# Selection between the windowed and the general edge path on all five engines of a two-layer GNN kernel

A Trainium2 kernel in raw Bass, reviewed for correctness before it was run.

## The reference

~~~python
import numpy as np
import jax
import jax.numpy as jnp
def _softmax(x, axis=-1):
    return jax.nn.softmax(x, axis=axis)
def _gelu(x):
    return jax.nn.gelu(x, approximate=True)
def _silu(x):
    return jax.nn.silu(x)
def _sigmoid(x):
    return jax.nn.sigmoid(x)
def _layernorm(x, axis=-1, eps=1e-05):
    m = jnp.mean(x, axis=axis, keepdims=True)
    v = jnp.var(x, axis=axis, keepdims=True)
    return (x - m) / jnp.sqrt(v + eps)
def _scatter_add(tgt, idx, src, axis=0):
    return tgt.at[idx].add(src)
def _segment_sum(src, seg, n):
    return jax.ops.segment_sum(src, seg, n)
kernel_name = 'mk_gnn_resnorm_d2_gnn_r8_b1e5bc'
def setup_inputs(seed: int=0):
    np.random.seed(seed)
    _w = jnp.asarray
    def _rec_inputs():
        import jax
        import jax.numpy as jnp
        _gk = jax.random.key(seed)
        x = -0.000202 + 1 * jax.random.normal(jax.random.fold_in(_gk, 1), (6250, 128), jnp.float32)
        _s = jax.random.randint(jax.random.fold_in(_gk, 2), (50000,), 0, 6250, jnp.int32)
        _d = jax.random.randint(jax.random.fold_in(_gk, 3), (50000,), 0, 6250, jnp.int32)
        _loop = jnp.arange(6250, dtype=jnp.int32)
        src = jnp.concatenate([_s, _d, _loop])
        dst = jnp.concatenate([_d, _s, _loop])
        _o = jnp.argsort(dst, stable=True)
        src = src[_o]
        dst = dst[_o]
        edge_attr_64 = 0.000102155 + 1.00015 * jax.random.normal(jax.random.fold_in(_gk, 12), (106250, 64), jnp.float32)
        edge_weight = jax.random.uniform(jax.random.fold_in(_gk, 14), (106250,), jnp.float32, 0.0, 0.999999)
        return (x, src, dst, edge_attr_64, edge_weight)
    x, src, dst, edge_attr_64, edge_weight = _rec_inputs()
    def _L0_gnn_setup():
        import jax, jax.numpy as jnp
        import numpy as np
        N_NODES = 6250
        N_EDGES = 200000
        IN_CH = 128
        HEAD = 8
        OUT_CH = 16
        LEAKY_ALPHA = 0.3
        key = jax.random.key(seed)
        k1, k2, k3, k4, k5, k6 = jax.random.split(key, 6)
        x = jax.random.normal(k1, (N_NODES, IN_CH), dtype=jnp.float32)
        w1 = jax.random.normal(k2, (IN_CH, HEAD * OUT_CH), dtype=jnp.float32) * (1.0 / np.sqrt(IN_CH))
        w2 = jax.random.normal(k3, (IN_CH, HEAD * OUT_CH), dtype=jnp.float32) * (1.0 / np.sqrt(IN_CH))
        a = jax.random.normal(k4, (1, HEAD * OUT_CH), dtype=jnp.float32) * 0.1
        src = jax.random.randint(k5, (N_EDGES,), 0, N_NODES, dtype=jnp.int32)
        tgt = jax.random.randint(k6, (N_EDGES,), 0, N_NODES, dtype=jnp.int32)
        return {'x': x, 'w1': w1, 'w2': w2, 'a': a, 'src': src, 'tgt': tgt}
    _L0_gnn_all = _L0_gnn_setup()
    _L0_gnn_in = {k: v for k, v in _L0_gnn_all.items() if k in ('w1', 'w2', 'a')}
    del _L0_gnn_all
    def _L1_gnn_setup():
        import jax, jax.numpy as jnp
        import numpy as np
        N_NODES = 12500
        N_EDGES = 62500
        IN_CH = 128
        EDGE_CH = 64
        def _glorot(key, shape):
            fan_in, fan_out = (shape[0], shape[1])
            lim = (6.0 / (fan_in + fan_out)) ** 0.5
            return jax.random.uniform(key, shape, jnp.float32, -lim, lim)
        key = jax.random.key(seed)
        ks = jax.random.split(key, 14)
        x = jax.random.normal(ks[0], (N_NODES, IN_CH), jnp.float32)
        edge_index = jax.random.randint(ks[1], (2, N_EDGES), 0, N_NODES, jnp.int64)
        edge_attr = jax.random.normal(ks[2], (N_EDGES, EDGE_CH), jnp.float32)
        timestamps = jax.random.uniform(ks[3], (N_EDGES,), jnp.float32)
        We1 = _glorot(ks[4], (EDGE_CH, 2 * EDGE_CH))
        be1 = jnp.zeros((2 * EDGE_CH,), jnp.float32)
        We2 = _glorot(ks[5], (2 * EDGE_CH, IN_CH))
        be2 = jnp.zeros((IN_CH,), jnp.float32)
        Wt = _glorot(ks[6], (1, IN_CH))
        bt = jnp.zeros((IN_CH,), jnp.float32)
        Wn1 = _glorot(ks[7], (2 * IN_CH, IN_CH))
        bn1 = jnp.zeros((IN_CH,), jnp.float32)
        Wn2 = _glorot(ks[8], (IN_CH, IN_CH))
        bn2 = jnp.zeros((IN_CH,), jnp.float32)
        return {'x': x, 'edge_index': edge_index, 'edge_attr': edge_attr, 'timestamps': timestamps, 'We1': We1, 'be1': be1, 'We2': We2, 'be2': be2, 'Wt': Wt, 'bt': bt, 'Wn1': Wn1, 'bn1': bn1, 'Wn2': Wn2, 'bn2': bn2}
    _L1_gnn_all = _L1_gnn_setup()
    _L1_gnn_in = {k: v for k, v in _L1_gnn_all.items() if k in ('We1', 'be1', 'We2', 'be2', 'Wt', 'bt', 'Wn1', 'bn1', 'Wn2', 'bn2')}
    del _L1_gnn_all
    return {'x': x, 'src': src, 'dst': dst, 'edge_attr_64': edge_attr_64, 'edge_weight': edge_weight, 'L0_gnn_w1': _L0_gnn_in['w1'], 'L0_gnn_w2': _L0_gnn_in['w2'], 'L0_gnn_a': _L0_gnn_in['a'], 'L1_gnn_We1': _L1_gnn_in['We1'], 'L1_gnn_be1': _L1_gnn_in['be1'], 'L1_gnn_We2': _L1_gnn_in['We2'], 'L1_gnn_be2': _L1_gnn_in['be2'], 'L1_gnn_Wt': _L1_gnn_in['Wt'], 'L1_gnn_bt': _L1_gnn_in['bt'], 'L1_gnn_Wn1': _L1_gnn_in['Wn1'], 'L1_gnn_bn1': _L1_gnn_in['bn1'], 'L1_gnn_Wn2': _L1_gnn_in['Wn2'], 'L1_gnn_bn2': _L1_gnn_in['bn2']}
def reference(x, src, dst, edge_attr_64, edge_weight, L0_gnn_w1, L0_gnn_w2, L0_gnn_a, L1_gnn_We1, L1_gnn_be1, L1_gnn_We2, L1_gnn_be2, L1_gnn_Wt, L1_gnn_bt, L1_gnn_Wn1, L1_gnn_bn1, L1_gnn_Wn2, L1_gnn_bn2):
    import jax
    import jax.numpy as jnp
    def _L0_gnn_ref(x, w1, w2, a, src, tgt):
        import jax, jax.numpy as jnp
        import numpy as np
        N_NODES = 6250
        N_EDGES = 200000
        IN_CH = 128
        HEAD = 8
        OUT_CH = 16
        LEAKY_ALPHA = 0.3
        hi = x[src] @ w1
        hj = x[tgt] @ w2
        e = jax.nn.leaky_relu(hi + hj, negative_slope=LEAKY_ALPHA)
        e = e * a
        logits = e.reshape(-1, HEAD, OUT_CH).sum(axis=-1)
        seg_max = jax.ops.segment_max(logits, tgt, num_segments=N_NODES)
        seg_max = jnp.where(jnp.isfinite(seg_max), seg_max, 0.0)
        exp = jnp.exp(logits - seg_max[tgt])
        seg_sum = jax.ops.segment_sum(exp, tgt, num_segments=N_NODES)
        attn = exp / seg_sum[tgt]
        msg = hi.reshape(-1, HEAD, OUT_CH) * attn[:, :, None]
        out = jax.ops.segment_sum(msg, tgt, num_segments=N_NODES)
        return out.reshape(N_NODES, HEAD * OUT_CH)
    def _L1_gnn_ref(x, edge_index, edge_attr, timestamps, We1, be1, We2, be2, Wt, bt, Wn1, bn1, Wn2, bn2):
        import jax, jax.numpy as jnp
        import numpy as np
        N_NODES = 12500
        N_EDGES = 62500
        IN_CH = 128
        EDGE_CH = 64
        def _glorot(key, shape):
            fan_in, fan_out = (shape[0], shape[1])
            lim = (6.0 / (fan_in + fan_out)) ** 0.5
            return jax.random.uniform(key, shape, jnp.float32, -lim, lim)
        ts = timestamps[:, None]
        ef = jax.nn.relu(edge_attr @ We1 + be1) @ We2 + be2
        tw = jax.nn.sigmoid(ts @ Wt + bt)
        ef = ef * tw
        row, col = (edge_index[0], edge_index[1])
        combined = jnp.concatenate([x[row], ef], axis=1)
        msg = jax.nn.relu(combined @ Wn1 + bn1) @ Wn2 + bn2
        out = jax.ops.segment_sum(msg, col, num_segments=x.shape[0])
        return out + x
    edge_index = jnp.stack([src, dst])
    x = _layernorm(x + _L0_gnn_ref(x, L0_gnn_w1, L0_gnn_w2, L0_gnn_a, src, dst), axis=-1)
    x = _layernorm(x + _L1_gnn_ref(x, edge_index, edge_attr_64, edge_weight, L1_gnn_We1, L1_gnn_be1, L1_gnn_We2, L1_gnn_be2, L1_gnn_Wt, L1_gnn_bt, L1_gnn_Wn1, L1_gnn_bn1, L1_gnn_Wn2, L1_gnn_bn2), axis=-1)
    return x
_drawn_inputs = setup_inputs
def setup_inputs(seed=0):
    import zlib
    import numpy as np
    out = dict(_drawn_inputs(seed))
    spreads = {'L1_gnn_be1': (0.0, 0.369),
     'L1_gnn_be2': (0.0, 0.1),
     'L1_gnn_bt': (0.0, 0.735),
     'L1_gnn_bn1': (0.0, 0.1),
     'L1_gnn_bn2': (0.0, 0.1)}
    factors = {'edge_weight': 8.0, 'L0_gnn_w2': 11.285, 'L1_gnn_Wt': 7.94}
    for name, (base, spread) in spreads.items():
        noise = np.random.default_rng([zlib.crc32(name.encode()), seed]).standard_normal(out[name].shape)
        drawn = base * np.exp(spread * noise) if base else spread * noise
        out[name] = jnp.asarray(drawn.astype(out[name].dtype))
    for name, factor in factors.items():
        out[name] = (out[name] * factor).astype(out[name].dtype)
    return out
~~~

## The kernel before

This version passed the check below.

Parts that the change does not touch are left out, as marked.

~~~python
from contextlib import ExitStack
import concourse.bass as bass
from concourse import mybir
ALU = mybir.AluOpType
ACT = mybir.ActivationFunctionType
F32 = mybir.dt.float32
BF16 = mybir.dt.bfloat16
I32 = mybir.dt.int32
AX = mybir.AxisListType
P = 128
C = 128
NODES = 6250
EDGES = 106250
HEADS = 8
HC = C // HEADS
DC = HEADS + 1
EC = 64
NB = -(-NODES // P)
NCH = 7
NC = NB // NCH
QE = 512
NQ = -(-EDGES // QE)
QP = NQ // 2
TAIL = EDGES - (NQ - 1) * QE
GQ, GT = 3, 12
NG = -(-NQ // GQ)
RG = 4
LASTQ = NQ - (NG - 1) * GQ
W = 64
NP = 6400
HALO = 2
BT = GT + 2 * HALO
NO_NODE = 30000
BIG = float(2 ** 100)
EPS = 1e-5
NT = -(-EDGES // P)
UB = 4
NU = NB // UB
HR = 3
RB = 4
# ... lines 41 to 48 left out
def build(nc, x, src, dst, attr, ew, w1, w2, a, We1, be1, We2, be2, Wt, bt, Wn1, bn1, Wn2, bn2,
          hi_d, y_d, rel_d, scan_d, max_d, sum_d, agg_d, out):
    with ExitStack() as ctx:
        def sb(name, shape, dt=F32):
            return ctx.enter_context(nc.sbuf_tensor(name, shape, dt))
        def sem(name):
            return ctx.enter_context(nc.semaphore(name))
        T = sb("T", [P, 2 * NB, 3, C], BF16)
        acc = sb("acc", [P, 2, NP])
        L = sb("L", [P, RG, BT * HEADS])
        G = sb("G", [P, RG, GT * C])
# ... lines 60 to 63 left out
        V = sb("V", [P, GQ, QE])
        E = sb("E", [P, GQ, QE])
# ... lines 66 to 72 left out
        XM = sb("XM", [P, P])
        EXT = sb("EXT", [P, P])
        EXs = sb("EXs", [P, GT, DC])
        R64 = sb("R64", [P, NQ * 4])
        IDX = sb("IDX", [P, NQ * 4], I32)
# ... lines 78 to 103 left out
        TF = T[:, :, :, :].rearrange("p b k c -> p (b k c)").bitcast(F32)
# ... lines 105 to 112 left out
        DR = V[0:QP, 0:2, :]
        DS = oh2[0:QP, 0:2 * QE].rearrange("p (k e) -> p k e", k=2)
# ... lines 115 to 122 left out
        count = link[:, 0:NB]
        unusual = sb("unusual", [1, 1], I32)
        odd = sb("odd", [P, 4])
        halves = Dbc[:, :, :].rearrange("p s e -> p (s e)").bitcast(F32)
# ... lines 127 to 129 left out
        LG = acc[:, :, :].rearrange("p k n -> p (k n)")
# ... lines 131 to 135 left out
        LB = msg[:, 0:HEADS * P].rearrange("p (h e) -> p h e", h=HEADS)
        LM = E[:, 0:2, :].rearrange("p k e -> p (k e)").rearrange("p (h e) -> p h e", h=HEADS)
# ... lines 138 to 142 left out
        CW = NCH * C
# ... lines 144 to 162 left out
        ps = [ctx.enter_context(nc.psum_tensor(f"ps{i}", [P, 512], F32)) for i in range(8)]
# ... lines 164 to 286 left out
        def _(sp):
            sp.dma_start(W12[:, 0:C], w1).then_inc(s_w, 16)
            sp.dma_start(W12[:, C:2 * C], w2).then_inc(s_w, 16)
            FB = NB - 1
# ... lines 291 to 322 left out
                                 hiS[:, r, :, :]).then_inc(s_hw[r], 16)
            sp.wait_ge(s_hic, NU + 1)
            sp.dma_start(hi_d[(NB - 1) * P:NB * P, :], hiS[:, 0, 0, :]).then_inc(s_hw[0], 16)
            sp.wait_ge(s_p, 1)
            H0 = HALO * P
            sp.dma_start(scan_d[0:H0].rearrange("(p e) -> p e", e=P), front).then_inc(s_sw, 16)
            sp.dma_start(scan_d[H0 + NQ * QE:H0 + NQ * QE + 16 * P].rearrange("(p e) -> p e", e=P),
                         back).then_inc(s_sw, 16)
            for k in range(2):
                at = k * QP * QE
                sp.dma_start(scan_d[H0 + at:H0 + at + QP * QE].rearrange("(p e) -> p e", e=QE),
                             DS[:, k, :]).then_inc(s_sw, 16)
                sp.dma_start(rel_d[at:at + QP * QE].rearrange("(p e) -> p e", e=QE),
                             D128[:, k, :]).then_inc(s_sw, 16)
            for b0, b1, units in ((0, 4 * UB, 4), (4 * UB, 8 * UB, 8), (8 * UB, NB, NU + 1)):
                sp.wait_ge(s_h3, units)
                sp.dma_start(T[0:W, 2 * b0 + 1:2 * b1:2, :, :], T[W:P, 2 * b0:2 * b1:2, :, :]).then_inc(s_odd, 16)
                first = max(b0 - 1, 0)
                sp.dma_start(T[W:P, 2 * first + 1:2 * b1 - 1:2, :, :],
                             T[0:W, 2 * first + 2:2 * b1:2, :, :]).then_inc(s_odd, 16)
            sp.wait_ge(s_sw, 16 * 6)
            sp.wait_ge(s_flag, 1)
            with sp.If(sp.value_load(unusual[0:1, 0:1], min_val=0, max_val=4 * P) > 0):
                sp.wait_ge(s_pre["fill"], 1)
                sp.wait_ge(s_zero, 2)
                sp.dma_start(max_d.rearrange("(p b) h -> p (b h)", p=P), msg[:, 0:NB * HEADS]
                             ).then_inc(s_pre["tables"], 16)
                sp.dma_start(sum_d.rearrange("(p b) c -> p (b c)", p=P), LG[:, 0:NB * (C + DC)]
                             ).then_inc(s_pre["tables"], 16)
                sp.wait_ge(s_2["turn"], NT + 1)
                with sp.Fori(0, NB) as b:
                    sp.wait_ge(s_2["back"], b + 1)
                    passed(sp, "sp")
                    sp.dma_start(oldR, sum_d[bass.ds(b * P, P), :]).then_inc(s_2["loaded"], 16)
                sp.wait_ge(s_2["back"], NB + 1)
            with sp.Else():
                def step(g, s, n):
                    f = stage(g, 0)
                    if f is not None:
                        need(sp, s_ohT, GQ * (f - RG + 1))
                        cnt = quads(f) * QE
                        sp.dma_start(Dbc[:, s, 0:cnt],
                                     rel_d[bass.ds(f * (GQ * QE), cnt)].rearrange("(o e) -> o e", o=1)
                                     .to_broadcast([P, cnt])).then_inc(s_db[s], 16)
                        need(sp, s_lx, f - RG + 1)
                        passed(sp, "sp")
                        sp.dma_start(Dsc[:, s, :], bass.AP(scan_d.tensor, f * (GT * P), [[P, BT], [1, P + 1]])
                                     ).then_inc(s_ds[s], 16)
                run_steps(sp, step)
                sp.wait_ge(s_acc, 2 * NQ)
            def load_x(c):
                if c >= NC:
                    return
                need(sp, s_m["xs"], c - 1)
                b1 = min((c + 1) * NCH, FB)
                if b1 < (c + 1) * NCH:
                    sp.dma_start(xc[c % 2][0:NODES - FB * P, NCH - 1, :], x[FB * P:NODES, :]).then_inc(s_mx[c % 2], 16)
                sp.dma_start(xc[c % 2][:, 0:b1 - c * NCH, :],
                             x[c * CW:b1 * P, :].rearrange("(b p) c -> p b c", p=P)).then_inc(s_mx[c % 2], 16)
            load_x(0)
            load_x(1)
            for c in range(NC):
                load_x(c + 2)
                sp.wait_ge(s_m["ys"], c + 1)
                sp.dma_start(y_d[c * CW:(c + 1) * CW, :].rearrange("(b p) c -> p b c", p=P),
                             yS[c % 2]).then_inc(s_yw[c % 2], 16)
            with sp.If(sp.value_load(unusual[0:1, 0:1], min_val=0, max_val=4 * P) > 0):
                sp.wait_ge(s_m["cl"], 1)
                sp.dma_start(agg_d.rearrange("(p b) c -> p (b c)", p=P), accH[:, 0:NB * C]
                             ).then_inc(s_3["table"], 16)
                def load_tile(t, n):
                    sp.wait_ge(s_3["turn"], t + 1)
                    passed(sp, "sp")
                    sp.dma_start(at0[0:n, :], attr[bass.ds(t * P, n), :]).then_inc(s_3["at"], 16)
                    sp.dma_start(ew0[:, 0:n], ew[bass.ds(t * P, n)].rearrange("(o e) -> o e", o=1)
                                 .to_broadcast([P, n])).then_inc(s_3["ew"], 16)
                with sp.Fori(0, NT - 1) as t:
                    load_tile(t, P)
                load_tile(NT - 1, EDGES - (NT - 1) * P)
                sp.wait_ge(s_3["turn"], NT + 1)
                with sp.Fori(0, NB) as b:
                    sp.wait_ge(s_3["back"], b + 1)
                    passed(sp, "sp")
                    sp.dma_start(oldR[:, 0:C], agg_d[bass.ds(b * P, P), :]).then_inc(s_3["loaded"], 16)
            with sp.Else():
                def load(q, r, last=False):
                    need(sp, s_b["at"], q - RB + 1)
                    need(sp, s_b["tw"], q - RB + 1)
                    if not last:
# ... lines 412 to 442 left out
        def _(pool):
            pool.memset(ident[:, :], 0.0).then_inc(s_c2, 1)
            pool.memset(down[:, :], 0.0).then_inc(s_c2, 1)
            pool.memset(up[:, :], 0.0).then_inc(s_c2, 1)
            pool.memset(Aw[:, :], 1.0).then_inc(s_c2, 1)
            pool.memset(X16[:, :], 1.0).then_inc(s_c2, 1)
            pool.iota(iotaI[:, :], [[1, W]], base=0, channel_multiplier=0).then_inc(s_c2, 1)
            pool.iota(pI[:, :], [[1, 1]], base=0, channel_multiplier=1).then_inc(s_c2, 1)
            pool.wait_ge(s_c2, 7)
            for m, off in ((ident, 0), (down, HEADS), (up, -HEADS)):
                pool.affine_select(out=m[:, :], in_=m[:, :], compare_op=ALU.not_equal, fill=1.0, base=off,
                                   pattern=[[-1, P]], channel_multiplier=1).then_inc(s_c, 1)
            pool.affine_select(out=Aw[:, :], in_=Aw[:, :], compare_op=ALU.is_ge, fill=0.0, base=0,
                               pattern=[[-HC, HEADS]], channel_multiplier=1).then_inc(s_c2, 1)
            pool.affine_select(out=X16[:, :], in_=X16[:, :], compare_op=ALU.is_ge, fill=0.0, base=0,
                               pattern=[[1, P]], channel_multiplier=-HEADS).then_inc(s_c2, 1)
            pool.wait_ge(s_c2, 9)
            pool.affine_select(out=X16[:, :], in_=X16[:, :], compare_op=ALU.is_ge, fill=0.0, base=HEADS - 1,
                               pattern=[[-1, P]], channel_multiplier=HEADS).then_inc(s_c, 1)
            pool.affine_select(out=Aw[:, :], in_=Aw[:, :], compare_op=ALU.is_ge, fill=0.0, base=HC - 1,
                               pattern=[[HC, HEADS]], channel_multiplier=-1).then_inc(s_c, 1)
            pool.wait_ge(s_flag, 1)
            for i in range(HR):
                pool.wait_ge(s_hw[i], 16 * (NU // HR + (i == 0)))
            pool.wait_ge(s_etc, 4)
            with pool.If(pool.value_load(unusual[0:1, 0:1], min_val=0, max_val=4 * P) > 0):
                def gathered(row, table, k, done):
                    pool.indirect_dma_start(out=row, out_offset=None, in_=table,
                                            in_offset=bass.IndirectOffsetOnAxis(ap=idx[:, 0, k:k + 1], axis=0)
                                            ).then_inc(done, 16)
                def scattered(row, table, done):
                    pool.indirect_dma_start(out=table, out_offset=bass.IndirectOffsetOnAxis(ap=idx[:, 0, 1:2], axis=0),
                                            in_=row, in_offset=None).then_inc(done, 16)
                pool.wait_ge(s_pre["tables"], 32)
                pool.wait_ge(s_pre["rows"], 1)
                pool.sem_inc(s_1["turn"], 1)
                with pool.Fori(0, NT) as t:
                    pool.wait_ge(s_1["idx"], t + 1)
                    passed(pool, "pool")
                    gathered(hiT, hi_d[:, :], 0, s_1["rows"])
                    gathered(xR, x[:, :], 2, s_1["rows"])
                    gathered(mOld, max_d[:, :], 1, s_1["rows"])
                    pool.wait_ge(s_1["new"], t + 1)
                    passed(pool, "pool")
                    scattered(mNew, max_d[:, :], s_1["stored"])
                    pool.wait_ge(s_1["stored"], 16 * (t + 1))
                    pool.sem_inc(s_1["turn"], 1)
                pool.sem_inc(s_2["turn"], 1)
# ... lines 491 to 494 left out
                    gathered(mOld, max_d[:, :], 1, s_2["rows"])
                    gathered(oldR, sum_d[:, :], 1, s_2["rows"])
                    pool.wait_ge(s_2["new"], t + 1)
                    passed(pool, "pool")
                    scattered(newR, sum_d[:, :], s_2["stored"])
                    pool.wait_ge(s_2["stored"], 16 * (t + 1))
                    pool.sem_inc(s_2["turn"], 1)
            with pool.Else():
                def step(g, s, n):
                    f = stage(g, 0)
                    if f is None:
                        return
                    pool.wait_ge(s_idx, f + 1)
                    need(pool, s_msg, f - RG + 1)
                    passed(pool, "pool")
                    for t in range(quads(f) * 4):
                        pool.indirect_dma_start(
                            out=G[:, s, t * C:(t + 1) * C], out_offset=None, in_=hi_d[:, :],
                            in_offset=bass.IndirectOffsetOnAxis(ap=idx[:, s, t:t + 1], axis=0)).then_inc(s_g[s][t // 4], 16)
                run_steps(pool, step)
            pool.wait_ge(s_yw[0], 16 * ((NC + 1) // 2))
            pool.wait_ge(s_yw[1], 16 * (NC // 2))
            with pool.If(pool.value_load(unusual[0:1, 0:1], min_val=0, max_val=4 * P) > 0):
                def gathered(row, table, k):
                    pool.indirect_dma_start(out=row, out_offset=None, in_=table,
                                            in_offset=bass.IndirectOffsetOnAxis(ap=idx[:, 0, k:k + 1], axis=0)
                                            ).then_inc(s_3["rows"], 16)
                pool.wait_ge(s_3["table"], 16)
                pool.sem_inc(s_3["turn"], 1)
                with pool.Fori(0, NT) as t:
                    pool.wait_ge(s_3["idx"], t + 1)
                    passed(pool, "pool")
                    gathered(hiT, y_d[:, :], 0)
                    gathered(oldR[:, 0:C], agg_d[:, :], 1)
                    pool.wait_ge(s_3["new"], t + 1)
                    passed(pool, "pool")
                    pool.indirect_dma_start(out=agg_d[:, :], out_offset=bass.IndirectOffsetOnAxis(ap=idx[:, 0, 1:2], axis=0),
                                            in_=newR[:, 0:C], in_offset=None).then_inc(s_3["stored"], 16)
                    pool.wait_ge(s_3["stored"], 16 * (t + 1))
                    pool.sem_inc(s_3["turn"], 1)
            with pool.Else():
                def gather_y(q, r):
                    pool.wait_ge(s_b["idx"], q + 1)
                    need(pool, s_b["zs"], q - RB + 1)
                    passed(pool, "pool")
# ... lines 540 to 548 left out
        HJ = [ps[5], ps[0], ps[1], ps[2]]
        U = ps[0:3]
# ... lines 551 to 553 left out
        def _(act):
# ... lines 555 to 573 left out
            act.wait_ge(s_etc, 4)
            for f in range(RG):
                stage_idx(f, f)
            def second_part(unit, r, blocks=UB):
                act.wait_ge(s_hr, unit + 1)
                act.activation(unit_of(unit, 1, blocks), hjr[:, r, 0:blocks, :], ACT.Copy).then_inc(s_h2, 1)
            def first_part(unit, r, blocks=UB):
                act.wait_ge(s_hh, unit + 1)
                act.activation(unit_of(unit, 0, blocks), HJ[r][:, 0:blocks * C].rearrange("p (b c) -> p b c", b=blocks),
                               ACT.Copy).then_inc(s_h1, 1)
            for r in range(4):
                first_part(r, r)
                if r:
                    second_part(r - 1, r - 1)
            with act.Fori(1, NU // 4) as k:
                for r in range(4):
                    first_part(4 * k + r, r)
                    second_part(4 * k + r - 1, (r - 1) % 4)
            first_part(NU, 0, 1)
            second_part(NU - 1, 3)
            second_part(NU, 0, 1)
            act.wait_ge(s_flag, 1)
            with act.If(act.value_load(unusual[0:1, 0:1], min_val=0, max_val=4 * P) > 0):
                def stage_rows(t, lists, done):
                    for k, rows in enumerate(lists):
                        ins = act.activation(idx[:, 0, k:k + 1], rows[:, bass.ds(t, 1)], ACT.Copy)
                    ins.then_inc(done, 1)
                with act.Fori(0, NT) as t:
                    act.wait_ge(s_1["turn"], t + 1)
                    stage_rows(t, (IDX, DSTi, DSTx), s_1["idx"])
                    act.wait_ge(s_1["xt"], t + 1)
                    act.activation(xRT, ps[0][:, 0:P], ACT.Copy).then_inc(s_1["xc"], 1)
                    act.wait_ge(s_1["u"], t + 1)
                    act.activation(u3, ps[2][:, 0:P], ACT.Copy, scale=0.3).then_inc(s_1["v"], 1)
                    act.wait_ge(s_1["log"], t + 1)
                    act.activation(LG[:, bass.ds(t * HEADS, HEADS)], ps[3][:, 0:HEADS], ACT.Copy).then_inc(s_1["lc"], 1)
                with act.Fori(0, NT) as t:
                    act.wait_ge(s_2["turn"], t + 1)
                    stage_rows(t, (IDX, DSTi), s_2["idx"])
                    act.wait_ge(s_2["less"], t + 1)
                    act.activation(R[:, C + 1:C + DC], less, ACT.Exp).then_inc(s_2["ex"], 1)
            with act.Else():
                def step(g, s, n):
                    f, b, p = stage(g, 0), stage(g, 1), stage(g, 2)
                    nq = quads(f) if f is not None else 0
# ... lines 619 to 654 left out
                        act.wait_ge(s_xm, b + 1)
                        need(act, s_ext, b)
                        act.activation(EXT[:, :], XM[:, :], ACT.Exp).then_inc(s_exp, 1)
                run_steps(act, step)
            def scale_rows(c, S, src_x, dst_x):
                act.wait_ge(S["nm"], c + 1)
                for i in range(NCH):
                    ins = act.activation(dst_x[:, i, :], src_x[:, i, :], ACT.Identity,
                                         bias=nm[:, c % 2, i:i + 1], scale=rs[:, c % 2, i:i + 1])
                ins.then_inc(S["x1"], 1)
            def deviation(c, S):
                act.wait_ge(S["ve"], c + 1)
                act.activation(sd[:, c % 2, :], ve[:, c % 2, :], ACT.Sqrt).then_inc(S["sd"], 1)
            for c in range(NC + 1):
                if c >= 1:
                    act.wait_ge(s_m["xT"], c)
                    need(act, s_m["y"], c - 1)
                    act.activation(x1T[:, 0:512], ps[2][:, :], ACT.Copy).then_inc(s_m["xTc"], 1)
                    act.activation(x1T[:, 512:CW], ps[3][:, 0:CW - 512], ACT.Copy).then_inc(s_m["xTc"], 1)
                if c < NC:
                    deviation(c, s_m)
                    scale_rows(c, s_m, xs[c % 2], X1[:, c * NCH:(c + 1) * NCH, :])
            with act.If(act.value_load(unusual[0:1, 0:1], min_val=0, max_val=4 * P) > 0):
                with act.Fori(0, NT) as t:
                    act.wait_ge(s_3["turn"], t + 1)
                    act.activation(idx[:, 0, 0:1], IDX[:, bass.ds(t, 1)], ACT.Copy)
                    act.activation(idx[:, 0, 1:2], DSTi[:, bass.ds(t, 1)], ACT.Copy).then_inc(s_3["idx"], 1)
                    act.wait_ge(s_3["h1"], t + 1)
                    act.activation(r1T, ps[2][:, 0:P], ACT.Relu, bias=cols[:, 1:2]).then_inc(s_3["r1"], 1)
                    act.wait_ge(s_3["ew"], 16 * (t + 1))
                    act.activation(twT, ew0, ACT.Sigmoid, bias=cols[:, 4:5], scale=cols[:, 3:4]).then_inc(s_3["tw"], 1)
                    act.wait_ge(s_3["zs"], t + 1)
                    act.activation(hR, zR, ACT.Relu).then_inc(s_3["h"], 1)
            with act.Else():
                def stage_b(q, r):
                    act.activation(idx[:, r, 0:4], IDX[:, bass.ds(q * 4, 4)], ACT.Copy).then_inc(s_b["idx"], 1)
                for q in range(RB):
                    stage_b(q, q)
                def edge(q, r, k):
                    z, e, h = later(q, 3), later(q, 2), later(q, 1)
                    if e is not None:
                        rr, kk = slot(r, k, 2)
                        act.wait_ge(s_ew[rr], 16 * (kk + 1))
                        need(act, s_b["efs"], e)
                        act.activation(twS, ewB[:, rr, :], ACT.Sigmoid, bias=cols[:, 4:5],
# ... lines 700 to 716 left out
        def _(dve):
# ... lines 718 to 760 left out
            dve.wait_ge(s_odd_s, 1)
            dve.tensor_copy(unusual[:, :], ps[5][0:1, 0:1]).then_inc(s_flag, 1)
            for i in range(4):
                lst, k = i // 2, i % 2
# ... lines 765 to 775 left out
                dve.tensor_tensor(hjr[:, r, 0:blocks, :], hj, unit_of(unit, 0, blocks),
                                  ALU.subtract).then_inc(s_hr, 1)
            def third_part(unit, r, blocks=UB):
                dve.wait_ge(s_h2, unit + 1)
                dve.tensor_tensor(unit_of(unit, 2, blocks), hjr[:, r, 0:blocks, :], unit_of(unit, 1, blocks),
                                  ALU.subtract).then_inc(s_h3, 1)
            for r in range(4):
                remainder(r, r)
                if r:
                    third_part(r - 1, r - 1)
            with dve.Fori(1, NU // 4) as k:
                for r in range(4):
                    remainder(4 * k + r, r)
                    third_part(4 * k + r - 1, (r - 1) % 4)
            remainder(NU, 0, 1)
            third_part(NU - 1, 3)
            third_part(NU, 0, 1)
            dve.wait_ge(s_sw, 16 * 6)
            dve.wait_ge(s_h3, NU + 1)
            dve.wait_ge(s_hh, NU + 1)
            dve.memset(acc[:, 0, :], 0.0).then_inc(s_zero, 1)
            dve.wait_ge(s_flag, 1)
            with dve.If(dve.value_load(unusual[0:1, 0:1], min_val=0, max_val=4 * P) > 0):
                dve.memset(acc[:, 1, :], 0.0).then_inc(s_zero, 1)
                dve.memset(ones, 1.0).then_inc(s_pre["ones"], 1)
                dve.tensor_copy(baseF, baseR[:, :]).then_inc(s_pre["base"], 1)
                dve.memset(msg[:, 0:NB * HEADS], -1e30).then_inc(s_pre["fill"], 1)
                dve.memset(R[:, C:C + 1], 1.0)
                dve.wait_ge(s_pre["dst"], 1)
                settled(dve.tensor_tensor(DSTf.rearrange("p (q j) -> p q j", j=4),
                                          ps[0][:, 0:NQ].unsqueeze(2).to_broadcast([P, NQ, 4]),
                                          R64[:, :].rearrange("p (q j) -> p q j", j=4), ALU.add))
                settled(dve.tensor_scalar(DSTf, DSTf, float(NODES), None, ALU.min))
                dve.tensor_scalar(DSTx, DSTf, float(NODES - 1), None, ALU.min)
                dve.tensor_copy(DSTi, DSTf).then_inc(s_pre["rows"], 1)
                def spread_destination(t, S):
                    dve.wait_ge(S["turn"], t + 1)
                    dve.tensor_copy(Dc, DSTf[:, bass.ds(t, 1)].to_broadcast([P, P])).then_inc(S["dc"], 1)
                    dve.wait_ge(S["dc"], t + 1)
                    dve.wait_ge(S["dt"], t + 1)
                with dve.Fori(0, NT) as t:
                    spread_destination(t, s_1)
                    dve.tensor_scalar(apart, ps[1][:, 0:P], Dc[:, 0:1], -BIG, ALU.not_equal,
                                      ALU.mult).then_inc(s_1["apart"], 1)
                    dve.wait_ge(s_1["v"], t + 1)
# ... lines 821 to 855 left out
            with dve.Else():
# ... lines 857 to 864 left out
                def step(g, s, n):
# ... lines 866 to 874 left out
                    def add(j):
# ... lines 876 to 878 left out
                        need(dve, s_acc, 2 * (p * GQ + j))
                        base = dve.value_load(baseR[0:1, bass.ds(p * GQ + j, 1)], min_val=0, max_val=NODES - 1)
                        w_ = acc[:, 0, bass.ds(base, W)]
                        dve.tensor_tensor(w_, AG[j % 2][:, 0:W], w_, ALU.add).then_inc(s_acc, 1)
# ... lines 883 to 953 left out
            BANKS = ((0, 4), (4, NCH - 4))
# ... lines 955 to 974 left out
                    dve.wait_ge(s_mx[c % 2], 16 * (c // 2 + 1) + 16 * (c == NC - 1))
                    dve.tensor_tensor(xs[c % 2], xs[c % 2], xc[c % 2], ALU.add).then_inc(s_m["xs"], 1)
                    moments(c, s_m)
                if c >= 2:
                    dve.wait_ge(s_m["y"], c - 1)
                    need(dve, s_yw[c % 2], 16 * ((c - 2) // 2))
                    for k, (b0, n) in enumerate(BANKS):
                        ins = dve.tensor_tensor(yS[c % 2][:, b0:b0 + n, :],
                                                ps[4 + k][:, 0:n * C].rearrange("p (b c) -> p b c", b=n),
                                                bn1B[:, :].unsqueeze(1).to_broadcast([P, n, C]), ALU.add)
                    ins.then_inc(s_m["ys"], 1)
                if c < NC:
                    factors(c, s_m)
            def add_shares(b):
                dve.tensor_scalar(share, bn2B[:, :], count[:, bass.ds(b, 1)], None,
                                  ALU.mult).then_inc(s_share, 1)
                dve.wait_ge(s_share, b + 1)
                row = X1[:, bass.ds(b, 1), :].rearrange("p b c -> p (b c)")
                dve.scalar_tensor_tensor(out=row, in0=row, scalar=2.0, in1=share, op0=ALU.mult,
                                         op1=ALU.add).then_inc(s_x2, 1)
            dve.memset(accH, 0.0).then_inc(s_m["cl"], 1)
            dve.wait_ge(s_m["cl"], 1)
            with dve.If(dve.value_load(unusual[0:1, 0:1], min_val=0, max_val=4 * P) > 0):
                with dve.Fori(0, NT) as t:
                    spread_destination(t, s_3)
                    dve.tensor_scalar(same, ps[1][:, 0:P], Dc[:, 0:1], None, ALU.is_equal).then_inc(s_3["same"], 1)
                    dve.wait_ge(s_3["t"], t + 1)
                    dve.tensor_copy(atT, ps[0][0:EC, 0:P]).then_inc(s_3["tc"], 1)
                    dve.wait_ge(s_3["ef"], t + 1)
                    dve.wait_ge(s_3["tw"], t + 1)
                    dve.scalar_tensor_tensor(out=efT, in0=ps[3][:, 0:P], scalar=cols[:, 2:3], in1=twT,
                                             op0=ALU.add, op1=ALU.mult).then_inc(s_3["efs"], 1)
                    dve.wait_ge(s_3["z"], t + 1)
                    dve.wait_ge(s_3["rows"], 32 * (t + 1))
                    dve.tensor_tensor(zR, ps[4][:, 0:C], hiT, ALU.add).then_inc(s_3["zs"], 1)
                    dve.wait_ge(s_3["sum"], t + 1)
                    dve.tensor_tensor(newR[:, 0:C], ps[5][:, 0:C], oldR[:, 0:C], ALU.add).then_inc(s_3["new"], 1)
                with dve.Fori(0, NB) as b:
                    add_shares(b)
                dve.wait_ge(s_3["turn"], NT + 1)
                dve.sem_inc(s_3["back"], 1)
                with dve.Fori(0, NB) as b:
                    dve.wait_ge(s_3["bt"], b + 1)
                    dve.tensor_copy(accH[:, bass.ds(b * P, P)], ps[0][:, 0:P]).then_inc(s_3["back"], 1)
            with dve.Else():
                def edge(q, r, k):
                    g4, z, e = later(q, 4), later(q, 3), later(q, 2)
                    t = later(q, 0)
                    if g4 is not None:
                        dve.wait_ge(s_b["agg"], g4 + 1)
                        need(dve, s_b["acc"], g4)
                        base = dve.value_load(baseR[0:1, bass.ds(g4, 1)], min_val=0, max_val=NODES - 1)
                        w_ = accH[:, bass.ds(base, W)]
                        dve.tensor_tensor(w_, ps[4][:, 0:W], w_, ALU.add).then_inc(s_b["acc"], 1)
# ... lines 1029 to 1070 left out
        def _(pe):
# ... lines 1072 to 1084 left out
                for b in range(unit * UB, min((unit + 1) * UB, NB)):
                    c0 = b % UB * C
                    ins = pe.matmul(banks[unit % turns][:, c0:c0 + C], xT[:, b * C:(b + 1) * C],
                                    W12[:, half * C:(half + 1) * C], start=True, stop=True)
                ins.then_inc(done, 1)
            for u in range(NU + 1):
                project(u, ps[2:2 + HR], HR, 0, s_hic, s_hp)
            pe.wait_ge(s_odd_q, 1)
            pe.matmul(ps[5][0:1, 0:1], odd[0:QP, 3:4], iotaF[0:QP, 1:2], start=True, stop=True).then_inc(s_odd_s, 1)
            for i in range(4):
                lst, k = i // 2, i % 2
                need(pe, s_etc, i - 1)
                for j in range(4):
                    ins = pe.transpose(ps[6 + i % 2][:, j * QP:(j + 1) * QP],
                                       (S4, DR)[lst][:, k, j * P:(j + 1) * P], ident[0:QP, 0:QP])
                ins.then_inc(s_et, 1)
            pe.wait_ge(s_flag, 1)
            for u in range(NU + 1):
                if u == 3:
                    pe.wait_ge(s_hic, NU + 1)
                project(u, HJ, 4, 1, s_hr, s_hh)
            pe.wait_ge(s_hr, NU + 1)
            with pe.If(pe.value_load(unusual[0:1, 0:1], min_val=0, max_val=4 * P) > 0):
                pe.wait_ge(s_pre["ones"], 1)
                pe.wait_ge(s_pre["base"], 1)
                pe.matmul(ps[0][:, 0:NQ], ones, baseF, start=True, stop=True).then_inc(s_pre["dst"], 1)
                def turn_destination(t, S):
                    pe.wait_ge(S["dc"], t + 1)
                    passed(pe, "pe")
                    pe.transpose(ps[1][:, 0:P], Dc, ident[:, :]).then_inc(S["dt"], 1)
                with pe.Fori(0, NT) as t:
                    turn_destination(t, s_1)
                    pe.wait_ge(s_1["rows"], 48 * (t + 1))
                    passed(pe, "pe")
                    pe.transpose(ps[0][:, 0:P], xR, ident[:, :]).then_inc(s_1["xt"], 1)
                    pe.wait_ge(s_1["xc"], t + 1)
                    passed(pe, "pe")
                    pe.matmul(ps[2][:, 0:P], hiT, ident[:, :], is_transpose=True, start=True, stop=False,
                              skip_group_check=True)
                    pe.matmul(ps[2][:, 0:P], W12[:, C:2 * C], xRT, start=False, stop=True,
                              skip_group_check=True).then_inc(s_1["u"], 1)
                    pe.wait_ge(s_1["e"], t + 1)
                    passed(pe, "pe")
                    pe.matmul(ps[3][:, 0:HEADS], uM, Aw[:, :], start=True, stop=True).then_inc(s_1["log"], 1)
                    pe.wait_ge(s_1["lb"], t + 1)
# ... lines 1130 to 1146 left out
            with pe.Else():
                def step(g, s, n):
                    f, b, p = stage(g, 0), stage(g, 1), stage(g, 2)
                    nq = quads(f) if f is not None else 0
                    def sums(j, of=None, lj=0):
# ... lines 1152 to 1161 left out
                        need(pe, s_lk, (f - 1) * GQ + j + 1)
                        col = pe.value_load(tabR[0:1, bass.ds(q, 1)], min_val=0, max_val=(2 * NB - 1) * 3 * C)
                        for i in range(4):
                            t = 4 * j + i
# ... lines 1166 to 1238 left out
            def bank(first, i):
                return ps[first + i // 4][:, (i % 4) * P:(i % 4 + 1) * P]
            for c in range(NC + 2):
                if c < NC:
                    need(pe, s_m["gat"], c)
                    for i in range(NCH):
                        n0 = (c * NCH + i) * P
                        pe.transpose(bank(0, i), accH[:, n0:n0 + P], ident[:, :])
                        ins = pe.transpose(ps[6][:, i * DC:(i + 1) * DC], accD[:, n0:n0 + P], ident[0:DC, 0:DC])
                    ins.then_inc(s_m["gT"], 1)
                if c >= 2:
                    pe.wait_ge(s_m["xTc"], 2 * (c - 1))
                    need(pe, s_m["ys"], c - 2)
                    for i in range(NCH):
                        ins = pe.matmul(bank(4, i), x1T[:, i * C:(i + 1) * C], wN1[:, 0, :], start=True, stop=True)
                    ins.then_inc(s_m["y"], 1)
                if 1 <= c <= NC:
                    pe.wait_ge(s_m["x1"], c)
                    need(pe, s_m["xTc"], 2 * (c - 1))
                    for i in range(NCH):
                        ins = pe.transpose(bank(2, i), X1[:, (c - 1) * NCH + i, :], ident[:, :])
                    ins.then_inc(s_m["xT"], 1)
            with pe.If(pe.value_load(unusual[0:1, 0:1], min_val=0, max_val=4 * P) > 0):
                with pe.Fori(0, NT) as t:
                    turn_destination(t, s_3)
                    pe.wait_ge(s_3["at"], 16 * (t + 1))
                    passed(pe, "pe")
                    pe.transpose(ps[0][0:EC, 0:P], at0, ident[:, :]).then_inc(s_3["t"], 1)
                    pe.wait_ge(s_3["tc"], t + 1)
                    passed(pe, "pe")
                    pe.matmul(ps[2][:, 0:P], wE1[:, :], atT, start=True, stop=True).then_inc(s_3["h1"], 1)
                    pe.wait_ge(s_3["r1"], t + 1)
                    passed(pe, "pe")
                    pe.matmul(ps[3][:, 0:P], wE2[:, :], r1T, start=True, stop=True).then_inc(s_3["ef"], 1)
                    pe.wait_ge(s_3["efs"], t + 1)
                    passed(pe, "pe")
                    pe.matmul(ps[4][:, 0:C], efT, wN1[:, 1, :], start=True, stop=True).then_inc(s_3["z"], 1)
                    pe.wait_ge(s_3["same"], t + 1)
                    pe.wait_ge(s_3["h"], t + 1)
                    passed(pe, "pe")
                    pe.matmul(ps[5][:, 0:C], same, hR, start=True, stop=True).then_inc(s_3["sum"], 1)
                with pe.Fori(0, NB) as b:
                    pe.wait_ge(s_3["loaded"], 16 * (b + 1))
                    passed(pe, "pe")
                    pe.transpose(ps[0][:, 0:P], oldR[:, 0:C], ident[:, :]).then_inc(s_3["bt"], 1)
# ... lines 1284 to 1327 left out
_INS = ["x", "src", "dst", "edge_attr_64", "edge_weight", "L0_gnn_w1", "L0_gnn_w2", "L0_gnn_a", "L1_gnn_We1",
        "L1_gnn_be1", "L1_gnn_We2", "L1_gnn_be2", "L1_gnn_Wt", "L1_gnn_bt", "L1_gnn_Wn1", "L1_gnn_bn1",
        "L1_gnn_Wn2", "L1_gnn_bn2"]
def kernel(**inputs):
# ... lines 1332 to 1336 left out
    for name in _INS:
        v = np.ascontiguousarray(inputs[name])
        arrays[f"in_{name}"] = v
        args.append(nc.dram_tensor(f"in_{name}", v.shape, mybir.dt.from_np(v.dtype), kind="ExternalInput").ap())
    hi_d = nc.dram_tensor("hi_rows", (NB * P, C), F32, kind="Internal").ap()
    y_d = nc.dram_tensor("y_rows", (NB * P, C), F32, kind="Internal").ap()
    rel_d = nc.dram_tensor("block_destinations", (NQ * QE,), BF16, kind="Internal").ap()
    scan_d = nc.dram_tensor("scan_destinations", (HALO * P + NQ * QE + 16 * P,), F32, kind="Internal").ap()
    out = nc.dram_tensor("out", (NODES, C), F32, kind="ExternalOutput").ap()
    max_d = nc.dram_tensor("segment_maxima", (NB * P, HEADS), F32, kind="Internal").ap()
    sum_d = nc.dram_tensor("attention_sums", (NB * P, C + DC), F32, kind="Internal").ap()
    agg_d = nc.dram_tensor("message_sums", (NB * P, C), F32, kind="Internal").ap()
# ... lines 1349 to 1352 left out
~~~

## The change

The kernel holds two complete implementations of each edge phase. One is a pipelined path for sorted destinations whose quads fit a 64-node window; the other is a general path that handles one 128-edge tile at a time with gathers and scatters through DRAM tables. A flag, `unusual`, is above 0 when quads break the window's assumptions. This version reverses the sense of the flag in every `If`, so that ordinary inputs run through the general path and its results are compared with the reference.

~~~diff
--- before.py
+++ after.py
@@ -341,9 +341,9 @@
                 sp.dma_start(T[W:P, 2 * first + 1:2 * b1 - 1:2, :, :],
                              T[0:W, 2 * first + 2:2 * b1:2, :, :]).then_inc(s_odd, 16)
             sp.wait_ge(s_sw, 16 * 6)
             sp.wait_ge(s_flag, 1)
-            with sp.If(sp.value_load(unusual[0:1, 0:1], min_val=0, max_val=4 * P) > 0):
+            with sp.If(sp.value_load(unusual[0:1, 0:1], min_val=0, max_val=4 * P) < 1):
                 sp.wait_ge(s_pre["fill"], 1)
                 sp.wait_ge(s_zero, 2)
                 sp.dma_start(max_d.rearrange("(p b) h -> p (b h)", p=P), msg[:, 0:NB * HEADS]
                              ).then_inc(s_pre["tables"], 16)
@@ -385,9 +385,9 @@
                 load_x(c + 2)
                 sp.wait_ge(s_m["ys"], c + 1)
                 sp.dma_start(y_d[c * CW:(c + 1) * CW, :].rearrange("(b p) c -> p b c", p=P),
                              yS[c % 2]).then_inc(s_yw[c % 2], 16)
-            with sp.If(sp.value_load(unusual[0:1, 0:1], min_val=0, max_val=4 * P) > 0):
+            with sp.If(sp.value_load(unusual[0:1, 0:1], min_val=0, max_val=4 * P) < 1):
                 sp.wait_ge(s_m["cl"], 1)
                 sp.dma_start(agg_d.rearrange("(p b) c -> p (b c)", p=P), accH[:, 0:NB * C]
                              ).then_inc(s_3["table"], 16)
                 def load_tile(t, n):
@@ -464,9 +464,9 @@
             pool.wait_ge(s_flag, 1)
             for i in range(HR):
                 pool.wait_ge(s_hw[i], 16 * (NU // HR + (i == 0)))
             pool.wait_ge(s_etc, 4)
-            with pool.If(pool.value_load(unusual[0:1, 0:1], min_val=0, max_val=4 * P) > 0):
+            with pool.If(pool.value_load(unusual[0:1, 0:1], min_val=0, max_val=4 * P) < 1):
                 def gathered(row, table, k, done):
                     pool.indirect_dma_start(out=row, out_offset=None, in_=table,
                                             in_offset=bass.IndirectOffsetOnAxis(ap=idx[:, 0, k:k + 1], axis=0)
                                             ).then_inc(done, 16)
@@ -513,9 +513,9 @@
                             in_offset=bass.IndirectOffsetOnAxis(ap=idx[:, s, t:t + 1], axis=0)).then_inc(s_g[s][t // 4], 16)
                 run_steps(pool, step)
             pool.wait_ge(s_yw[0], 16 * ((NC + 1) // 2))
             pool.wait_ge(s_yw[1], 16 * (NC // 2))
-            with pool.If(pool.value_load(unusual[0:1, 0:1], min_val=0, max_val=4 * P) > 0):
+            with pool.If(pool.value_load(unusual[0:1, 0:1], min_val=0, max_val=4 * P) < 1):
                 def gathered(row, table, k):
                     pool.indirect_dma_start(out=row, out_offset=None, in_=table,
                                             in_offset=bass.IndirectOffsetOnAxis(ap=idx[:, 0, k:k + 1], axis=0)
                                             ).then_inc(s_3["rows"], 16)
@@ -592,9 +592,9 @@
             first_part(NU, 0, 1)
             second_part(NU - 1, 3)
             second_part(NU, 0, 1)
             act.wait_ge(s_flag, 1)
-            with act.If(act.value_load(unusual[0:1, 0:1], min_val=0, max_val=4 * P) > 0):
+            with act.If(act.value_load(unusual[0:1, 0:1], min_val=0, max_val=4 * P) < 1):
                 def stage_rows(t, lists, done):
                     for k, rows in enumerate(lists):
                         ins = act.activation(idx[:, 0, k:k + 1], rows[:, bass.ds(t, 1)], ACT.Copy)
                     ins.then_inc(done, 1)
@@ -673,9 +673,9 @@
                     act.activation(x1T[:, 512:CW], ps[3][:, 0:CW - 512], ACT.Copy).then_inc(s_m["xTc"], 1)
                 if c < NC:
                     deviation(c, s_m)
                     scale_rows(c, s_m, xs[c % 2], X1[:, c * NCH:(c + 1) * NCH, :])
-            with act.If(act.value_load(unusual[0:1, 0:1], min_val=0, max_val=4 * P) > 0):
+            with act.If(act.value_load(unusual[0:1, 0:1], min_val=0, max_val=4 * P) < 1):
                 with act.Fori(0, NT) as t:
                     act.wait_ge(s_3["turn"], t + 1)
                     act.activation(idx[:, 0, 0:1], IDX[:, bass.ds(t, 1)], ACT.Copy)
                     act.activation(idx[:, 0, 1:2], DSTi[:, bass.ds(t, 1)], ACT.Copy).then_inc(s_3["idx"], 1)
@@ -794,9 +794,9 @@
             dve.wait_ge(s_h3, NU + 1)
             dve.wait_ge(s_hh, NU + 1)
             dve.memset(acc[:, 0, :], 0.0).then_inc(s_zero, 1)
             dve.wait_ge(s_flag, 1)
-            with dve.If(dve.value_load(unusual[0:1, 0:1], min_val=0, max_val=4 * P) > 0):
+            with dve.If(dve.value_load(unusual[0:1, 0:1], min_val=0, max_val=4 * P) < 1):
                 dve.memset(acc[:, 1, :], 0.0).then_inc(s_zero, 1)
                 dve.memset(ones, 1.0).then_inc(s_pre["ones"], 1)
                 dve.tensor_copy(baseF, baseR[:, :]).then_inc(s_pre["base"], 1)
                 dve.memset(msg[:, 0:NB * HEADS], -1e30).then_inc(s_pre["fill"], 1)
@@ -993,9 +993,9 @@
                 dve.scalar_tensor_tensor(out=row, in0=row, scalar=2.0, in1=share, op0=ALU.mult,
                                          op1=ALU.add).then_inc(s_x2, 1)
             dve.memset(accH, 0.0).then_inc(s_m["cl"], 1)
             dve.wait_ge(s_m["cl"], 1)
-            with dve.If(dve.value_load(unusual[0:1, 0:1], min_val=0, max_val=4 * P) > 0):
+            with dve.If(dve.value_load(unusual[0:1, 0:1], min_val=0, max_val=4 * P) < 1):
                 with dve.Fori(0, NT) as t:
                     spread_destination(t, s_3)
                     dve.tensor_scalar(same, ps[1][:, 0:P], Dc[:, 0:1], None, ALU.is_equal).then_inc(s_3["same"], 1)
                     dve.wait_ge(s_3["t"], t + 1)
@@ -1103,9 +1103,9 @@
                 if u == 3:
                     pe.wait_ge(s_hic, NU + 1)
                 project(u, HJ, 4, 1, s_hr, s_hh)
             pe.wait_ge(s_hr, NU + 1)
-            with pe.If(pe.value_load(unusual[0:1, 0:1], min_val=0, max_val=4 * P) > 0):
+            with pe.If(pe.value_load(unusual[0:1, 0:1], min_val=0, max_val=4 * P) < 1):
                 pe.wait_ge(s_pre["ones"], 1)
                 pe.wait_ge(s_pre["base"], 1)
                 pe.matmul(ps[0][:, 0:NQ], ones, baseF, start=True, stop=True).then_inc(s_pre["dst"], 1)
                 def turn_destination(t, S):
@@ -1257,9 +1257,9 @@
                     need(pe, s_m["xTc"], 2 * (c - 1))
                     for i in range(NCH):
                         ins = pe.transpose(bank(2, i), X1[:, (c - 1) * NCH + i, :], ident[:, :])
                     ins.then_inc(s_m["xT"], 1)
-            with pe.If(pe.value_load(unusual[0:1, 0:1], min_val=0, max_val=4 * P) > 0):
+            with pe.If(pe.value_load(unusual[0:1, 0:1], min_val=0, max_val=4 * P) < 1):
                 with pe.Fori(0, NT) as t:
                     turn_destination(t, s_3)
                     pe.wait_ge(s_3["at"], 16 * (t + 1))
                     passed(pe, "pe")
~~~

## The check

The check is the build for the chip, then a run in the instruction-level simulator with its race detector on. The run must end, and the outputs must be finite and agree with the reference within bounds. The ways it can end:

A. it passes
B. a data race: two accesses to the same memory (SBUF, PSUM or DRAM) that nothing orders, a PSUM bank conflict among them
C. a semaphore race: a wait that different increments can meet, or an increment or clear that is not ordered with a wait and can change what the wait sees
D. deadlock or hang: instructions wait on each other for ever, whether the build finds the cycle, the simulator stops, or the run times out
E. NaN or inf turns up in an output or on the way
F. wrong values: finite, but they differ from the reference by more than the check allows
G. a read of memory that was never written or still holds another tile's data, or an access out of bounds
H. the build refuses the kernel: no space, an operand or instruction that the hardware rules do not allow, or a check of the builder such as low-precision accumulation
I. the chip stops the program with an error

## The review, before the run

**Which path runs.** `unusual` is a count copied from `ps[5][0:1, 0:1]`. Sorted destinations average 17 edges per node, so a 512-edge quad spans about 30 nodes, below `W = 64`. The count should be 0, and `< 1` sends every engine into the general body.

**Consistency.** Ten conditions change, two on each of sp, pool, act, dve and pe. The visible code has no eleventh. All engines read one dedicated tensor after `s_flag`, so a split decision is not visible.

**Pass 1.**
- Tables: sp waits for `s_pre["fill"]` and `s_zero` 2. The table needs 49·137 = 6713 columns of `LG`, more than the 6400 of `acc[:, 0, :]`, so the second memset is really needed and is waited for.
- Pool waits for `s_pre["tables"]` 32 before the first turn. `msg` and `LG` are therefore not rewritten under those DMAs.
- Three gathers give 48 per trip, matching `48 * (t + 1)`. The last value is 39888, far above anything in the fast path but under 16 bits.
- The scatter is closed by `pool.wait_ge(s_1["stored"], 16 * (t + 1))` before the next turn, so the next gather from `max_d` is ordered.
- `idx`, `hiT`, `xR` and `mOld` are rewritten only after that turn.
- `ps[0]` first holds the broadcast bases. dve reads them before `s_pre["rows"]`, and pool waits for that before opening trip 0.
- In `ps[2]` an fp32 transpose opens the group and a matmul adds to it. The Trainium skill's page on PSUM says an fp32 transpose sets the written bits, so the addition holds.

**Pass 2.** `s_2["turn"]` ends at `NT + 1`, which sp awaits. The read-back alternates `back` and `loaded` with one `oldR`, and sp ends on `NB + 1`.

**Pass 3.**
- `agg_d` is seeded from `accH` after `s_m["cl"]`.
- sp loads 830 full tiles and one of 10 edges. The other rows of `at0` and columns of `ew0` keep earlier finite data, not unwritten bytes.
- `32 * (t + 1)` matches two gathers. `Dc` and `ps[1]` are guarded by `dc` and `dt`; `ps[0]` to `ps[5]` each pass from PE to one reader by semaphore.
- The read-back starts only after dve sees turn `NT + 1`. It then adds 1 to `back`, plus one per block.

**Indices.** `DSTf` is base plus relative destination, clipped to 6250, inside the 6272-row tables. `DSTx` is clipped to 6249, inside `x`. Padding edges fall on row 6250, which is not part of the output.

**Repeated destinations.** The skill's DMA page says only one writer of a repeated row lands. Here all duplicates hold the same value: `same` gives equal columns for equal destinations, and `oldR` comes from the same row. One winner is enough.

**Numerics.** The visible DRAM tables of the general path are fp32. `-BIG` is added only to logits of other destinations, and 0 to the rest. The initial maximum of -1e30 is replaced for every real node, because each has a self-loop.

**Least trusted place.** sp issues six DMAs that shift `T` and count on `s_odd`. In the fast path PE must wait for them before using `T`. No visible line of the general path waits on `s_odd`. If views of `T` through `TF` serve as scratch there, or as buffers of the normalisation loop, something must order them. If nothing does, the detector reports a race, however much time separates the accesses. Likewise `DSTi` must survive the normalisation loop until pass 3, and its storage is among the lines left out.

**Length.** About 11 indirect DMAs per tile over 831 tiles make some 9100, against roughly 1700 in the fast path. The run is longer but finite; no cycle of waits appears.

The visible handshakes close, and the general path carries `passed` and `settled` guards.

Chances: A 0.63, B 0.15, C 0.03, D 0.06, E 0.02, F 0.06, G 0.03, H 0.01, I 0.01.

Forecast: A.

## The result

The version failed with a data race.

~~~text
RaceCondition: Single-core race (core 0)
WRITE(oh) without proper synchronization with prior op READ(oh) which is DVE instruction #16140, but this WRITE is only synchronized with DVE instructions through #16139.
Prior Instruction I-4665 : DVE TensorScalarPtr out=[dt.float32@T_set:R[DVE_tmp_4663][[18816, 128], [1, 128]]] in=[dt.float32@T_set:R[DVE_tmp_4663][[18816, 128], [1, 128]], 2, dt.float32@oh_set:[[768, 128], [1, 128]]] op0=AluOpType.mult reverse0=False op1=AluOpType.add reverse1=False apply_transpose=False is_tensor_scalar_addr=False is_scalar_tensor_tensor=True is_tensor_tensor_scan=False negate_second_output=False  update:S[shares_added]++1
Current Instruction I-4651 : DVE TensorScalarPtr out=[dt.float32@oh_set:[[768, 128], [1, 128]]] in=[dt.float32@bn2B_set:[[128, 128], [1, 128]], dt.float32@link_set:R[DVE_tmp_4654][[129, 128], [1, 1]]] op0=AluOpType.mult reverse0=False op1=AluOpType.bypass reverse1=False apply_transpose=False is_tensor_scalar_addr=False is_scalar_tensor_tensor=False is_tensor_tensor_scan=False negate_second_output=False  update:S[shares_ready]++1
~~~

## The repair

A later version passed the same check. Against the failing version:

~~~diff
--- before.py
+++ after.py
@@ -1005,18 +1005,19 @@
                     dve.scalar_tensor_tensor(out=efT, in0=ps[3][:, 0:P], scalar=cols[:, 2:3], in1=twT,
                                              op0=ALU.add, op1=ALU.mult).then_inc(s_3["efs"], 1)
                     dve.wait_ge(s_3["z"], t + 1)
                     dve.wait_ge(s_3["rows"], 32 * (t + 1))
                     dve.tensor_tensor(zR, ps[4][:, 0:C], hiT, ALU.add).then_inc(s_3["zs"], 1)
                     dve.wait_ge(s_3["sum"], t + 1)
                     dve.tensor_tensor(newR[:, 0:C], ps[5][:, 0:C], oldR[:, 0:C], ALU.add).then_inc(s_3["new"], 1)
                 with dve.Fori(0, NB) as b:
                     add_shares(b)
+                    dve.wait_ge(s_x2, b + 1)
                 dve.wait_ge(s_3["turn"], NT + 1)
                 dve.sem_inc(s_3["back"], 1)
                 with dve.Fori(0, NB) as b:
                     dve.wait_ge(s_3["bt"], b + 1)
                     dve.tensor_copy(accH[:, bass.ds(b * P, P)], ps[0][:, 0:P]).then_inc(s_3["back"], 1)
             with dve.Else():
                 def edge(q, r, k):
                     g4, z, e = later(q, 4), later(q, 3), later(q, 2)
                     t = later(q, 0)
~~~

## Why

The fault lies in `add_shares` when the general path calls it in a bare loop. The helper does two Vector operations per block.

- `dve.tensor_scalar(share, bn2B[:, :], count[:, bass.ds(b, 1)], None, ALU.mult).then_inc(s_share, 1)` writes `share`.
- After `dve.wait_ge(s_share, b + 1)`, `dve.scalar_tensor_tensor(out=row, in0=row, scalar=2.0, in1=share, ...)` reads `share` and adds 1 to `s_x2`.

`share` has no index in `b`, so every trip uses the same bytes, which the message names as a part of `oh`. The general path runs this back to back:

`with dve.Fori(0, NB) as b:`
`    add_shares(b)`

**Order of events.** In trip `b` the engine writes `share`, waits for `s_share` to reach `b + 1`, and issues the read. Trip `b + 1` starts at once with a new write of `share`. Between the read and that write nothing waits on `s_x2`, the only semaphore that the read raises. The wait on `s_share` proves that the earlier write has finished and says nothing of the read that follows it. This is a write after read across the back edge of a loop, on one engine.

**The message fits in each part.** The current instruction writes `oh` from `bn2B` and a `[P, 1]` column of `link`; `count` is `link[:, 0:NB]`. It updates `shares_ready`, which is `s_share`. The prior instruction has multiply then add, a row of `T` chosen by a register, and `oh` as second tensor. It updates `shares_added`, which is `s_x2`. The read is Vector instruction #16140 and the write is ordered only through #16139. That agrees with the last wait on `s_share`, which covers the `tensor_scalar` that comes before the read and not the read itself. The later access also carries the smaller static number, I-4651 against I-4665, as the next trip of one loop body does.

**What the change did.** The loop stood in the earlier version unaltered. There, `> 0` kept the engines out of it when the flag was 0. Turning the ten conditions to `< 1` ran it, and so brought the missing wait to light. The reversed conditions did not make the race.

**The repair.** Its only new line is `dve.wait_ge(s_x2, b + 1)` after `add_shares(b)`. One increment per trip against `b + 1` makes each trip wait for its own read before the next write, so it supplies the order that was absent and is a cure. Nothing else differs from the failing version, so the ten `< 1` conditions remain in the version that passed. The wait after the last trip has no later write of `share` in this loop to protect.

**What stays open.** The message does not say in which trip the race was found, and no count of Vector instructions can be made with lines left out. Whether and how the fast path calls `add_shares`, and what separates any such calls, is not settled. A second `share` buffer used in turn, with the wait one trip behind, would also order the accesses; not run.

## On a chip

No chip run is shown. The Trainium skill's page "VectorE: DVE Perf Modes" measures stale data for an unguarded read after write on this engine; it gives no case of a write after read between two instructions, where harm would need the older operation to read after the newer one has written, in a single in-order queue. Harm looks unlikely, but nothing shown proves the order safe without the wait.

## The review in hindsight

The review forecast A and missed the fault. Its Pass 3 goes from "`ps[0]` to `ps[5]` each pass from PE to one reader by semaphore" straight to "The read-back starts only after dve sees turn `NT + 1`". The loop between those two, `with dve.Fori(0, NB) as b:` over `add_shares(b)`, is never mentioned. The closing line "The visible handshakes close" thus covered a loop that had not been checked.

The helper and its call were both in print. Writing out two trips shows it: write `share`, wait `s_share`, read `share` and raise `s_x2`, write `share` again. Searching the lines printed before the review for a wait on `s_x2` finds none.

The handshakes traced were mostly those between engines. The two Vector operations of `add_shares`, which share one scratch tile, were not traced, although the helper's own `dve.wait_ge(s_share, b + 1)` shows that this code waits even within one engine.

The review gave B a chance of 0.15, and the race it named was over `T` and `s_odd`. The later version passed with no change there, so that suspicion was not what failed.

## What to carry to other kernels

When a change sends execution into a branch that the check had never entered, review that whole branch as new code, including helpers it shares with the proven branch. For each scratch tile in a loop, write out two trips and find the wait that orders the last read of one trip before the first write of the next. A wait on the semaphore of the write does not cover the read that follows it, and the race detector holds two Vector operations to this as well. A semaphore that is raised every trip and waited on nowhere in the loop is a cue to look.
